# A change to a kernel

A Trainium2 kernel in Tile for eight cores. Each change is traced through the code before it is run; then its result is given, and at the end why.

## The inputs

From the reference program:

~~~python
kernel_name = 'mk_adaln_d1_jaxref_r8_0b6c38'
~~~

The reference program's inputs, by name, type and shape, before any split over the cores:

~~~text
L0_attn_x: bfloat16 [8, 512, 256]
L0_attn_W_Q: bfloat16 [16, 128, 256]
L0_attn_W_K: bfloat16 [16, 128, 256]
L0_attn_W_V: bfloat16 [16, 128, 256]
L0_attn_W_O: bfloat16 [16, 256, 128]
L0_ffn_Wg: bfloat16 [256, 8]
L0_ffn_bg: bfloat16 [8]
L0_ffn_Wgate: bfloat16 [6, 256, 128]
L0_ffn_bgate: bfloat16 [6, 128]
L0_ffn_Wup: bfloat16 [6, 256, 128]
L0_ffn_bup: bfloat16 [6, 128]
L0_ffn_Wdown: bfloat16 [6, 128, 256]
L0_ffn_bdown: bfloat16 [6, 256]
L0_ffn_Ws_up: bfloat16 [256, 256]
L0_ffn_bs_up: bfloat16 [256]
L0_ffn_Ws_down: bfloat16 [256, 256]
L0_ffn_bs_down: bfloat16 [256]
L0_c: bfloat16 [8, 256]
L0_wmod: bfloat16 [256, 1536]
~~~

## The kernel

This version passes the check below.

~~~python
import math
import concourse.bass as bass
import concourse.tile as tile
from concourse import mybir
from concourse.libnrt import ArmIdentity, get_dma_mask_from_physical
F32 = mybir.dt.float32
BF = mybir.dt.bfloat16
ACT = mybir.ActivationFunctionType
ALU = mybir.AluOpType
AX = mybir.AxisListType
POOL = mybir.EngineType.Pool
NH, DH, D, S = 16, 128, 256, 512
NT = 4
NE, H = 6, 128
SCALE = 1.0 / math.sqrt(DH)
EPS = 1e-5
def input_shard_spec():
    b = ("core_a", "core_b", "hbm")
    return {"L0_attn_x": (b, None, None), "L0_c": (b, None)}
def kernel(tc: tile.TileContext, ins: dict, outs: list) -> None:
    nc = tc.nc
    out = outs[0]
    x = ins["L0_attn_x"]
    with (
        tc.sbuf_pool(name="const", bufs=1) as cst,
        tc.sbuf_pool(name="work", bufs=3) as wk,
        tc.psum_pool(name="ps", bufs=8) as ps,
    ):
        xs = cst.tile([128, NT, D], BF, name="xs")
        rows = cst.tile([14, 128], BF, name="rows")
        wmod = cst.tile([128, 2, 6 * D], BF, name="wmod")
        wq = cst.tile([128, NH, D], BF, name="wq")
        wk_ = cst.tile([128, NH, D], BF, name="wk")
        wv = cst.tile([128, NH, D], BF, name="wv")
        wo = cst.tile([128, NH, 2, 128], BF, name="wo")
        wg = cst.tile([128, 2, 8], BF, name="wg")
        bg = cst.tile([1, 8], BF, name="bg")
        wga = cst.tile([128, 2, NE, H], BF, name="wga")
        wup = cst.tile([128, 2, NE, H], BF, name="wup")
        wsu = cst.tile([128, 2, 2 * H], BF, name="wsu")
        wdn = cst.tile([128, NE + 2, D], BF, name="wdn")
        bdn = cst.tile([8, D], BF, name="bdn")
        xr = x[0].rearrange("(t p) d -> p t d", p=128)
        cT = cst.tile([128, 2], BF, name="cT")
        nc.sync.dma_start(out=xs[:, 0:2, :], in_=xr[:, 0:2, :])
        nc.scalar.dma_start(out=xs[:, 2:4, :], in_=xr[:, 2:4, :])
        nc.scalar.dma_start(out=cT[:], in_=ins["L0_c"][0].rearrange("(k p) -> p k", p=128))
        wmr = ins["L0_wmod"].rearrange("(k p) n -> p k n", p=128)
        wqr = ins["L0_attn_W_Q"].rearrange("h e d -> e h d")
        wkr = ins["L0_attn_W_K"].rearrange("h e d -> e h d")
        wvr = ins["L0_attn_W_V"].rearrange("h e d -> e h d")
        wor = ins["L0_attn_W_O"].rearrange("h (p k) e -> p h k e", k=2)
        def load_qkv(a, b):
            nc.sync.dma_start(out=wq[:, a:b], in_=wqr[:, a:b])
            nc.sync.dma_start(out=wk_[:, a:b], in_=wkr[:, a:b])
            nc.sync.dma_start(out=wv[:, a:b], in_=wvr[:, a:b])
        nc.sync.dma_start(out=wq[:, 0:2], in_=wqr[:, 0:2])
        nc.sync.dma_start(out=wmod[:, :, 0:2 * D], in_=wmr[:, :, 0:2 * D])
        nc.sync.dma_start(out=wk_[:, 0:2], in_=wkr[:, 0:2])
        nc.sync.dma_start(out=wv[:, 0:2], in_=wvr[:, 0:2])
        load_qkv(2, 4)
        nc.sync.dma_start(out=wmod[:, :, 2 * D:], in_=wmr[:, :, 2 * D:])
        nc.sync.dma_start(out=wo[:, 0:4], in_=wor[:, 0:4])
        for a in range(4, 16, 4):
            load_qkv(a, a + 4)
            nc.sync.dma_start(out=wo[:, a:a + 4], in_=wor[:, a:a + 4])
            if a == 4:
                nc.sync.dma_start(out=rows[0:6, :], in_=ins["L0_ffn_bgate"][:, :])
                nc.sync.dma_start(out=rows[6:12, :], in_=ins["L0_ffn_bup"][:, :])
                nc.sync.dma_start(out=rows[12:14, :], in_=ins["L0_ffn_bs_up"][:].rearrange("(a b) -> a b", a=2))
        nc.sync.dma_start(out=wg[:], in_=ins["L0_ffn_Wg"].rearrange("(k p) n -> p k n", p=128))
        nc.sync.dma_start(out=bg[:], in_=ins["L0_ffn_bg"][None, :])
        for k in range(2):
            nc.sync.dma_start(out=wga[:, k], in_=ins["L0_ffn_Wgate"].rearrange("n (k p) h -> k p n h", p=128)[k])
            nc.sync.dma_start(out=wup[:, k], in_=ins["L0_ffn_Wup"].rearrange("n (k p) h -> k p n h", p=128)[k])
        nc.sync.dma_start(out=wsu[:], in_=ins["L0_ffn_Ws_up"].rearrange("(k p) n -> p k n", p=128))
        nc.sync.dma_start(out=wdn[:, 0:NE], in_=ins["L0_ffn_Wdown"].rearrange("n p d -> p n d"))
        nc.sync.dma_start(out=wdn[:, NE:], in_=ins["L0_ffn_Ws_down"].rearrange("(n p) d -> p n d", p=128))
        ident = cst.tile([128, 128], BF, name="ident")
        nc.gpsimd.memset(ident[:], 1.0)
        nc.gpsimd.affine_select(ident[:], ident[:], [[1, 128]], ALU.is_equal, 0.0, base=0, channel_multiplier=-1)
        mhalf = cst.tile([128, NT], F32, name="mhalf")
        nc.gpsimd.memset(mhalf[:], -0.5)
        nc.gpsimd.memset(bdn[:], 0.0)
        nc.sync.dma_start(out=bdn[0:6, :], in_=ins["L0_ffn_bdown"][:, :])
        nc.sync.dma_start(out=bdn[6:7, :], in_=ins["L0_ffn_bs_down"][None, :])
        ones = cst.tile([128, 128], BF, name="ones")
        nc.vector.memset(ones[:], 1.0)
        shift = cst.tile([128, 1], F32, name="shift")
        nc.vector.memset(shift[:], -18.0)
        V = cst.tile([128, NT, NH, 130], BF, name="V")
        sel = cst.tile([8, NE, 128], BF, name="sel")
        def layernorm(src, tiles, dst_bf, name):
            ln_apply(src, tiles, dst_bf, ln_stats(src, tiles, name))
        def ln_stats(src, tiles, name):
            n = len(tiles)
            st = wk.tile([128, n, 6], F32, name="st" + name, tag="st")
            mv = wk.tile([128, n, 2], F32, name="mv" + name, tag="mv")
            rs = wk.tile([128, n], F32, name="rs" + name, tag="rs")
            for i, t in enumerate(tiles):
                nc.vector.bn_stats(st[:, i, :], src[:, t, :])
                nc.vector.bn_aggr(mv[:, i, :], st[:, i, :])
            nc.vector.tensor_scalar(rs[:], mv[:, :, 1], EPS, None, ALU.add)
            nc.gpsimd.tensor_tensor(rs[:], rs[:], mhalf[:, 0:n], ALU.pow)
            return mv, rs
        def ln_apply(src, tiles, dst_bf, stats):
            mv, rs = stats
            for i, t in enumerate(tiles):
                nc.vector.tensor_scalar(dst_bf[:, i, :], src[:, t, :], mv[:, i, 0:1], rs[:, i:i + 1],
                                        ALU.subtract, ALU.mult)
        sc_e = cst.tile([128, 2], F32, name="sc_e")
        sc_r = cst.tile([128, 2], F32, name="sc_r")
        sc_f = cst.tile([128, 2], F32, name="sc_f")
        scT = cst.tile([128, 2, 3], BF, name="scT")
        mod = cst.tile([128, 12], F32, name="mod")
        diag = cst.tile([128, 4, 128], BF, name="diag")
        gb = cst.tile([128, D], BF, name="gb")
        rt = cst.tile([128, 14], F32, name="rt")
        def silu_c():
            nc.scalar.activation(sc_e[:], cT[:], ACT.Exp, scale=-1.0)
            nc.vector.tensor_scalar(sc_e[:], sc_e[:], 1.0, None, ALU.add)
            nc.vector.reciprocal(sc_r[:], sc_e[:])
            nc.vector.tensor_tensor(scT[:, :, 0], cT[:], sc_r[:], ALU.mult)
        def mod_h():
            m_ps = ps.tile([128, 4], F32, name="m_psh", tag="b")
            for j in range(4):
                for k in range(2):
                    nc.tensor.matmul(m_ps[:, j:j + 1], wmod[:, k, j * 128:(j + 1) * 128], scT[:, k, 0:1],
                                     start=(k == 0), stop=(k == 1 and j < 2))
                if j >= 2:
                    nc.tensor.matmul(m_ps[:, j:j + 1], ones[0:1, :], ones[0:1, 0:1], start=False, stop=True)
            nc.vector.tensor_copy(mod[:, 0:4], m_ps[:])
        def silu_split():
            nc.vector.tensor_tensor(sc_f[:], cT[:], sc_r[:], ALU.mult)
            for i in range(3):
                if i:
                    nc.vector.tensor_copy(scT[:, :, i], sc_f[:])
                if i < 2:
                    nc.vector.tensor_tensor(sc_f[:], sc_f[:], scT[:, :, i], ALU.subtract)
        def mod_rest():
            m_ps = ps.tile([128, 8, 3], F32, name="m_psr", tag="b")
            for j in range(4, 12):
                for k in range(2):
                    if j < 6:
                        w = wmod[:, k, 2 * D:3 * D].rearrange("a (p j) -> a j p", j=2)[:, j - 4, :]
                    else:
                        c = (j + 4 if j < 8 else j - 2) * 128
                        w = wmod[:, k, c:c + 128]
                    nc.tensor.matmul(m_ps[:, j - 4, :], w, scT[:, k, :], start=(k == 0), stop=(k == 1))
            nc.vector.tensor_reduce(mod[:, 4:12], m_ps[:], AX.X, ALU.add)
            sg = cst.tile([128, 4], F32, name="gsign")
            m = mod[:, 4:8]
            nc.vector.tensor_scalar(sg[:], m, 0.0, 2.0, ALU.is_ge, ALU.mult)
            nc.vector.tensor_scalar(sg[:], sg[:], -1.0, None, ALU.add)
            nc.vector.tensor_tensor(m, m, sg[:], ALU.mult)
            nc.vector.tensor_scalar(m, m, 0.25, None, ALU.max)
            nc.vector.tensor_tensor(m, m, sg[:], ALU.mult)
            for k in range(4):
                nc.vector.tensor_scalar(diag[:, k, :], ident[:], mod[:, 4 + k:5 + k], None, ALU.mult)
            nc.vector.tensor_scalar(mod[:, 10:12], mod[:, 10:12], 1.0, None, ALU.add)
        def gb_row():
            g_ps = ps.tile([128, D], F32, name="g_ps", tag="b")
            for k in range(2):
                nc.tensor.matmul(g_ps[:, k * 128:(k + 1) * 128], ones[:], diag[:, 2 + k, :], start=True, stop=True)
            nc.vector.tensor_copy(gb[:], g_ps[:])
            rt_ps = ps.tile([128, 14], BF, name="rt_ps", tag="b")
            nc.tensor.transpose(rt_ps[:], rows[:], ident[0:14, 0:14])
            nc.vector.tensor_copy(rt[:], rt_ps[:])
        hn = cst.tile([128, NT, D], BF, name="hn")
        hT = cst.tile([128, 2, S], BF, name="hT")
        wdg = wdn
        bdg = bdn
        def LN1_a():
            layernorm(xs, [0, 1], hn, "1a")
            layernorm(xs, [2, 3], hn[:, 2:4, :], "1b")
        def LN1_b():
            for hf in range(2):
                c = slice(hf * 256, hf * 256 + 256)
                tps = [ps.tile([128, 256], BF, name=f"tp{k}{hf}", tag="b") for k in range(2)]
                for k in range(2):
                    for i in range(2):
                        nc.tensor.transpose(tps[k][:, i * 128:(i + 1) * 128], hn[:, hf * 2 + i, k * 128:(k + 1) * 128],
                                            ident[:])
                nc.scalar.activation(hT[:, 0, c], tps[0][:], ACT.Identity, bias=mod[:, 0:1], scale=mod[:, 2:3])
                nc.vector.tensor_scalar(hT[:, 1, c], tps[1][:], mod[:, 3:4], mod[:, 1:2], ALU.mult, ALU.add)
        WT = cst.tile([128, NH, 3, 2, 128], BF, name="WT")
        WoT = cst.tile([128, NH, D], BF, name="WoT")
        QT = cst.tile([128, NH, S], BF, name="QT")
        KT = cst.tile([128, NH, S], BF, name="KT")
        zT = cst.tile([128, NH, S], BF, name="zT")
        def weights(h):
            tp = ps.tile([128, 6, 128], BF, name=f"wt{h}", tag="b")
            for m, w in enumerate((wq, wk_, wv)):
                for k in range(2):
                    nc.tensor.transpose(tp[:, m * 2 + k, :], w[:, h, k * 128:(k + 1) * 128], ident[:])
            if h < 2:
                nc.scalar.activation(WT[:, h], tp[:], ACT.Copy)
            else:
                nc.vector.tensor_copy(WT[:, h], tp[:])
        def weights_o(h):
            tp = ps.tile([128, 2, 128], F32, name=f"wot{h}", tag="b")
            for k in range(2):
                nc.tensor.matmul(tp[:, k, :], wo[:, h, k, :], diag[:, k, :], start=True, stop=True)
            nc.vector.tensor_copy(WoT[:, h, :].rearrange("e (p k) -> e k p", k=2), tp[:])
        def proj(h):
            for m, dst, eng in ((0, QT, "a"), (1, KT, "a")):
                p_ps = ps.tile([128, S], F32, name=f"qk{h}_{m}", tag="b")
                for k in range(2):
                    nc.tensor.matmul(p_ps[:], WT[:, h, m, k, :], hT[:, k, :], start=(k == 0), stop=(k == 1))
                if eng == "a":
                    nc.scalar.activation(dst[:, h, :], p_ps[:], ACT.Copy)
                else:
                    nc.vector.tensor_copy(dst[:, h, :], p_ps[:])
        def projv(h):
            for t2 in range(2):
                p_ps = ps.tile([128, 2, 2, 128], F32, name=f"v{h}_{t2}", tag="b")
                for i in range(2):
                    t = t2 * 2 + i
                    for k in range(2):
                        nc.tensor.matmul(p_ps[:, i], hT[:, k, t * 128:(t + 1) * 128], WT[:, h:h + 2, 2, k, :],
                                         start=(k == 0), stop=(k == 1))
                nc.scalar.activation(V[:, t2 * 2:t2 * 2 + 2, h:h + 2, 0:128], p_ps[:], ACT.Copy)
        rls = cst.tile([128, NH, NT], F32, name="rls")
        pts = {}
        zs = {}
        def scores(h, half):
            q0 = half * 256
            for bi, kts in enumerate([[0, 1]] if half == 0 else [[0, 1], [2, 3]]):
                n = 512 if (half == 1 and bi == 0) else 384
                s_ps = ps.tile([128, n], F32, name=f"s{h}_{half}_{bi}", tag="b")
                P = wk.tile([128, n], BF, name=f"p{h}_{half}_{bi}", tag=f"P{n}_{bi}", bufs=4)
                off = 0
                for kt in kts:
                    lo = max(q0, kt * 128)
                    w = q0 + 256 - lo
                    nc.tensor.matmul(s_ps[:, off:off + w], KT[:, h, kt * 128:(kt + 1) * 128], QT[:, h, lo:lo + w],
                                     start=True, stop=True)
                    for t in range(lo // 128, half * 2 + 2):
                        pts[(h, kt, t)] = P[:, off + t * 128 - lo:off + t * 128 - lo + 128]
                    off += w
                nc.scalar.activation(P[:], s_ps[:], ACT.Exp, bias=shift[:], scale=SCALE)
                if n == 384:
                    dg = P[:].rearrange("p (a b) -> p a b", a=3)[:, 0::2, :]
                    nc.gpsimd.affine_select(dg, dg, [[0, 2], [1, 128]], ALU.is_ge, 0.0, base=0, channel_multiplier=-1)
        def pv(h, half):
            z_ps = ps.tile([128, 2, 130], F32, name=f"z{h}_{half}", tag="b")
            for i in range(2):
                t = half * 2 + i
                for kt in range(t + 1):
                    nc.tensor.matmul(z_ps[:, i, 0:129], pts.pop((h, kt, t)), V[:, kt, h, 0:129], start=(kt == 0), stop=(kt == t))
            rl = rls[:, h, half * 2:half * 2 + 2]
            nc.vector.reciprocal(rl, z_ps[:, :, 128])
            z = wk.tile([128, 2, 128], BF, name=f"zz{h}_{half}", tag="zz", bufs=3)
            nc.vector.tensor_tensor(z[:], z_ps[:, :, 0:128], rl[:, :, None].broadcast_to([128, 2, 128]), ALU.mult)
            zs[(h, half)] = z
        def ztrans(h, half):
            t_ps = ps.tile([128, 256], BF, name=f"zt{h}_{half}", tag="b")
            z = zs.pop((h, half))
            for i in range(2):
                nc.tensor.transpose(t_ps[:, i * 128:(i + 1) * 128], z[:, i, :], ident[:])
            nc.vector.tensor_copy(zT[:, h, half * 256:half * 256 + 256], t_ps[:])
        acc = {}
        def wout(h, half):
            if h == 0:
                acc[half] = ps.tile([128, 2, D], F32, name=f"o{half}", tag="b")
            for i in range(2):
                t = half * 2 + i
                nc.tensor.matmul(acc[half][:, i, :], zT[:, h, t * 128:(t + 1) * 128], WoT[:, h, :],
                                 start=(h == 0 and i == 0), stop=(h == NH - 1), skip_group_check=True)
            if h == NH - 1:
                for i in range(2):
                    t = half * 2 + i
                    nc.vector.tensor_tensor(x2[:, t, :], acc[half][:, i, :], xs[:, t, :], ALU.add)
        x2 = cst.tile([128, NT, D], F32, name="x2")
        ws = [cst.tile([128, 2, 8], BF, name=f"w{i}") for i in range(2)]
        for i in range(2):
            nc.vector.memset(ws[i][:], 1.0)
        h2T_ = [cst.tile([128, 2, 256], BF, name=f"h2T{i}") for i in range(2)]
        hid_ = [cst.tile([128, NE + 2, 256], BF, name=f"hid{i}") for i in range(2)]
        wT_ = [cst.tile([8, 256], BF, name=f"wT{i}") for i in range(2)]
        st2, h2Ts, wTs = {}, {}, {}
        def ln2_stats(half):
            st2[half] = ln_stats(x2, [half * 2, half * 2 + 1], f"2{half}")
            h2Ts[half] = h2T_[half]
        def ln2_norm(half):
            hn2 = wk.tile([128, 2, D], BF, name=f"hn2_{half}", tag="hn2", bufs=2)
            ln_apply(x2, [half * 2, half * 2 + 1], hn2, st2[half])
            st2[half] = hn2, h2T_[half]
        def ln2_a(half):
            ln2_stats(half)
            ln2_norm(half)
        def ln2_b(half):
            hn2, h2T = st2[half]
            for k in range(2):
                tp = ps.tile([128, 2, 256], BF, name=f"tp2{half}_{k}", tag="b")
                for i in range(2):
                    nc.tensor.transpose(tp[:, k, i * 128:(i + 1) * 128], hn2[:, i, k * 128:(k + 1) * 128], ident[:])
                if k == 0:
                    nc.scalar.activation(h2T[:, k, :], tp[:, k, :], ACT.Identity, bias=mod[:, 8:9], scale=mod[:, 10:11])
                else:
                    nc.vector.tensor_scalar(h2T[:, k, :], tp[:, k, :], mod[:, 11:12], mod[:, 9:10], ALU.mult, ALU.add)
        def router_a(half):
            h2T = h2Ts[half]
            gt_ps = ps.tile([128, 2, 8], F32, name=f"gt{half}", tag="b")
            for i in range(2):
                for k in range(2):
                    nc.tensor.matmul(gt_ps[:, i, :], h2T[:, k, i * 128:(i + 1) * 128], wg[:, k, :],
                                     start=(k == 0), stop=False)
                nc.tensor.matmul(gt_ps[:, i, :], ones[0:1, :], bg[:], start=False, stop=True)
            gl = wk.tile([128, 2, 8], F32, name=f"gl{half}", tag="gl")
            srt = wk.tile([128, 2, 8], F32, name=f"srt{half}", tag="srt")
            msk = wk.tile([128, 2, 8], F32, name=f"msk{half}", tag="msk")
            sm = wk.tile([128, 2], F32, name=f"sm{half}", tag="sm")
            for i in range(2):
                nc.vector.max(srt[:, i, :], gt_ps[:, i, :])
            nc.vector.tensor_tensor(gl[:], gt_ps[:], srt[:, :, 0:1].broadcast_to([128, 2, 8]), ALU.subtract)
            nc.scalar.activation(gl[:], gl[:], ACT.Tanh, scale=0.5)
            nc.vector.tensor_tensor(msk[:], gt_ps[:], srt[:, :, 5:6].broadcast_to([128, 2, 8]), ALU.is_ge)
            st2[half] = gl, msk, sm
        def router_c(half):
            gl, msk, sm = st2[half]
            nc.vector.scalar_tensor_tensor(msk[:], gl[:], 1.0, msk[:], ALU.add, ALU.mult)
            nc.vector.tensor_scalar(gl[:], gl[:], -1.0, 1.0, ALU.mult, ALU.add)
            nc.vector.reciprocal(gl[:], gl[:])
            nc.vector.tensor_tensor(gl[:], msk[:], gl[:], ALU.mult)
            nc.vector.tensor_reduce(sm[:], gl[:], AX.X, ALU.add)
            nc.vector.reciprocal(sm[:], sm[:])
            nc.vector.tensor_tensor(ws[half][:, :, 0:6], gl[:, :, 0:6], sm[:, :, None].broadcast_to([128, 2, 6]), ALU.mult)
        def router_b(half):
            w = ws[half]
            w_ps = ps.tile([8, 256], BF, name=f"wps{half}", tag="b")
            for i in range(2):
                nc.tensor.transpose(w_ps[:, i * 128:(i + 1) * 128], w[:, i, :], ident[:])
            wT = wT_[half]
            nc.vector.tensor_copy(wT[:], w_ps[:])
            wTs[half] = wT
        y = hn
        fst = {}
        def ffn_gu(half, n, later=None):
            if n == 0:
                fst[half] = hid_[half]
            hid, h2T = fst[half], h2Ts[half]
            gu = ps.tile([128, 2, 256], F32, name=f"gu{half}_{n}", tag="b")
            if n < NE:
                for j, w in enumerate((wga, wup)):
                    for k in range(2):
                        nc.tensor.matmul(gu[:, j], w[:, k, n, :], h2T[:, k, :], start=(k == 0), stop=(k == 1))
                sg = wk.tile([128, 256], BF, name=f"sg{half}_{n}", tag="sg")
                nc.scalar.activation(sg[:], gu[:, 0], ACT.Silu, bias=rt[:, n:n + 1])
                def product():
                    nc.vector.scalar_tensor_tensor(hid[:, n, :], gu[:, 1], rt[:, 6 + n:7 + n], sg[:], ALU.add, ALU.mult)
                if later is None:
                    product()
                else:
                    later.append(product)
            else:
                for j in range(2):
                    for k in range(2):
                        nc.tensor.matmul(gu[:, j], wsu[:, k, j * 128:(j + 1) * 128], h2T[:, k, :],
                                         start=(k == 0), stop=(k == 1))
                for j in range(2):
                    nc.scalar.activation(hid[:, NE + j, :], gu[:, j], ACT.Silu, bias=rt[:, 12 + j:13 + j])
        def ffn_w(half, n):
            wb = ps.tile([128, 2, 256], F32, name=f"wb{half}_{n}", tag="b")
            for j in range(2):
                nc.tensor.matmul(wb[:, j], sel[:, n + j, :], wTs[half][:], start=True, stop=True)
            wbs = wk.tile([128, 2, 256], BF, name=f"wbs{half}_{n}", tag="wbs", bufs=3)
            nc.scalar.activation(wbs[:], wb[:], ACT.Copy)
            h = fst[half][:, n:n + 2, :]
            nc.vector.tensor_tensor(h, h, wbs[:], ALU.mult)
        def ffn_down(half, i):
            hid, wT = fst[half], wTs[half]
            y_ps = ps.tile([128, D], F32, name=f"y{half}_{i}", tag="b")
            order = [NE, NE + 1] + list(range(NE))
            for n in order:
                nc.tensor.matmul(y_ps[:], hid[:, n, i * 128:(i + 1) * 128], wdg[:, n, :], start=(n == NE), stop=False)
            nc.tensor.matmul(y_ps[:], wT[:, i * 128:(i + 1) * 128], bdg[:], start=False, stop=True)
            nc.vector.tensor_tensor(y[:, half * 2 + i, :], y_ps[:], x2[:, half * 2 + i, :], ALU.add)
        def row_check():
            ok = wk.tile([128, 2, NH * NT], BF, name="ok", tag="ok", bufs=1)
            r = rls[:].rearrange("p a b -> p (a b)")
            nc.gpsimd.tensor_scalar(ok[:, 0], r, 1e-22, None, ALU.is_ge)
            nc.gpsimd.tensor_scalar(ok[:, 1], r, 1e22, None, ALU.is_le)
            return ok
        def row_total(ok):
            c_ps = ps.tile([1, 2 * NH * NT], F32, name="c_ps", tag="b")
            nc.tensor.matmul(c_ps[:], ones[:, 0:1], ok[:].rearrange("p a b -> p (a b)"), start=True, stop=True)
            flag = cst.tile([1, 1], mybir.dt.int32, name="flag")
            with nc.allow_low_precision("an exact integer count"):
                nc.vector.tensor_reduce(flag[:], c_ps[:], AX.X, ALU.add)
            return flag
        def safe_attention():
            with tc.For_i(0, NH) as h:
                hs = bass.ds(h, 1)
                for t in range(NT):
                    n = (t + 1) * 128
                    s_ps = ps.tile([128, n], F32, name=f"fs{t}", tag="b")
                    nc.tensor.matmul(s_ps[:], QT[:, hs, t * 128:n], KT[:, hs, 0:n], start=True, stop=True)
                    sm = x2[:, t % 2 * 2:t % 2 * 2 + 2, :].rearrange("p a b -> p (a b)")
                    nc.scalar.activation(sm[:, 0:n], s_ps[:], ACT.Copy, scale=SCALE)
                    nc.gpsimd.affine_select(sm[:, n - 128:n], sm[:, n - 128:n], [[-1, 128]], ALU.is_ge, -1e9, base=0,
                                            channel_multiplier=1)
                    mx = wk.tile([128, 2], F32, name=f"fmx{t}", tag="fmx", bufs=1)
                    nc.vector.tensor_reduce(mx[:, 0:1], sm[:, 0:n], AX.X, ALU.max)
                    nc.vector.tensor_scalar(sm[:, 0:n], sm[:, 0:n], mx[:, 0:1], None, ALU.subtract)
                    nc.scalar.activation(sm[:, 0:n], sm[:, 0:n], ACT.Exp, accum_out=mx[:, 1:2])
                    nc.vector.reciprocal(mx[:, 1:2], mx[:, 1:2])
                    P = wk.tile([128, S], BF, name=f"fp{t}", tag="P512_0", bufs=4)
                    nc.vector.tensor_scalar(P[:, 0:n], sm[:, 0:n], mx[:, 1:2], None, ALU.mult)
                    t_ps = ps.tile([128, n], BF, name=f"ft{t}", tag="b")
                    for kt in range(t + 1):
                        nc.tensor.transpose(t_ps[:, kt * 128:(kt + 1) * 128], P[:, kt * 128:(kt + 1) * 128], ident[:])
                    PT = wk.tile([128, S], BF, name=f"fpt{t}", tag="P512_0", bufs=4)
                    nc.vector.tensor_copy(PT[:, 0:n], t_ps[:])
                    z_ps = ps.tile([128, 128], F32, name=f"fz{t}", tag="b")
                    for kt in range(t + 1):
                        nc.tensor.matmul(z_ps[:], V[:, kt, hs, 0:128], PT[:, kt * 128:(kt + 1) * 128],
                                         start=(kt == 0), stop=(kt == t))
                    nc.vector.tensor_copy(zT[:, hs, t * 128:n], z_ps[:])
        def redo():
            safe_attention()
            for half in range(2):
                for h in range(NH):
                    wout(h, half)
                ln2_a(half)
                ln2_b(half)
                if half == 0:
                    router_a(0)
                    router_c(0)
                    router_b(0)
                    for n in range(NE + 1):
                        ffn_gu(0, n)
                    for n in range(0, NE, 2):
                        ffn_w(0, n)
        def prep_ffn(n):
            if n < NE + 2:
                nc.gpsimd.tensor_tensor(wdg[:, n], wdn[:, n], gb[:], ALU.mult)
            else:
                nc.gpsimd.tensor_tensor(bdg[:], bdn[:], gb[0:8, :], ALU.mult)
        gath = cst.tile([128, 7, NT, D], BF, name="gath")
        def warm(name, n, cols=256):
            d_ps = ps.tile([128, cols], F32, name="warm" + name, tag="b")
            for i in range(n):
                nc.tensor.matmul(d_ps[:].rearrange("p (a b) -> p a b", b=128), ones[:],
                                 ones[:, None, :].broadcast_to([128, cols // 128, 128]), start=True, stop=True)
        def at(f, h, *a):
            if 0 <= h < NH:
                f(h, *a)
        nc.gpsimd.memset(V[:, :, 0:2, 128:130], 1.0)
        with tc.manual_schedule(engines={mybir.EngineType.PE, POOL}):
            silu_c()
            LN1_a()
            warm("a", 21)
            weights(0)
            weights(1)
            mod_h()
            warm("b", 4)
            LN1_b()
            nc.gpsimd.memset(V[:, :, 2:NH, 128:130], 1.0)
            warm("d", 4)
            proj(0)
            projv(0)
            silu_split()
            weights(2)
            proj(1)
            mod_rest()
            for h in range(NH + 5):
                at(weights, h + 3)
                at(weights_o, h - 2)
                at(scores, h, 0)
                if h % 2 == 1:
                    at(projv, h + 1)
                at(pv, h - 1, 0)
                at(proj, h + 2)
                at(ztrans, h - 2, 0)
                at(wout, h - 4, 0)
                if h == 1:
                    nc.gpsimd.memset(sel[:], 1.0)
                if h == 2:
                    nc.gpsimd.affine_select(sel[:], sel[:], [[1, NE], [0, 128]], ALU.is_equal, 0.0, base=0,
                                            channel_multiplier=-1)
                if h == 5:
                    gb_row()
                if 8 <= h < 17:
                    prep_ffn(h - 8)
                if h >= NH:
                    at(scores, h - NH, 1)
                    at(pv, h - NH - 2, 1)
                    at(ztrans, h - NH - 3, 1)
            ln2_a(0)
            for h in range(5, NH + 1):
                at(scores, h, 1)
                at(pv, h - 2, 1)
                at(ztrans, h - 3, 1)
                at(wout, h - 5, 1)
                if h == 9:
                    ln2_b(0)
                if h == 11:
                    router_a(0)
                    router_c(0)
                if h == 14:
                    router_b(0)
        with tc.manual_schedule(engines={mybir.EngineType.PE, POOL, mybir.EngineType.DVE, mybir.EngineType.Activation}):
            ffn_gu(0, 0)
            wout(12, 1)
            pv(15, 1)
            ztrans(14, 1)
            ffn_gu(0, 1)
            wout(13, 1)
            ztrans(15, 1)
            ok = row_check()
            wout(14, 1)
            ffn_gu(0, 2)
            wout(15, 1)
            ffn_w(0, 0)
            ln2_stats(1)
            ffn_gu(0, 3)
            ffn_w(0, 2)
            ffn_gu(0, 4)
            ln2_norm(1)
            ffn_gu(0, 5)
            flag = row_total(ok)
            ffn_gu(0, 6)
            warm("c", 8)
            ln2_b(1)
            ffn_w(0, 4)
            warm("e", 4)
        total = nc.values_load(flag[0:1, 0:1], min_val=0, max_val=256 * NH * NT,
                               skip_runtime_bounds_check_because="two tests of 128 * NH * NT rows")
        with tc.If(total != 256 * NH * NT, preferred_fallthrough_block=False):
            redo()
        with tc.manual_schedule(engines={mybir.EngineType.PE, POOL, mybir.EngineType.DVE, mybir.EngineType.Activation}):
            ffn_gu(1, 0)
            router_a(1)
            ffn_down(0, 0)
            ffn_gu(1, 1)
            ffn_gu(1, 2)
            router_c(1)
            ffn_gu(1, 3)
            ffn_gu(1, 4)
            router_b(1)
            ffn_gu(1, 5)
            ffn_w(1, 0)
            ffn_w(1, 2)
            ffn_down(0, 1)
            ffn_gu(1, 6)
            ffn_w(1, 4)
            for i in range(2):
                ffn_down(1, i)
        arms = [ArmIdentity(k, n=128) for k in range(128)]
        by_logical = {a.logical: a.pa for a in arms}
        pieces = [(0, 1), (1, 2), (2, 3), (3, 4)]
        with tc.collective(replica_groups=[list(range(8))], shared_outs=[gath[:]], sems=len(pieces)) as cc:
            for arm in tc.SwitchCoreId([POOL, mybir.EngineType.SP], n=128):
                r = arm.logical % 8
                base = arm.logical - r
                dst = by_logical[base]
                for (t0, t1), recv in zip(pieces, cc.sems):
                    if r == 0:
                        inc = sum(bin(get_dma_mask_from_physical(by_logical[base + k].phys, dst.phys)).count("1")
                                  for k in range(1, 8))
                        cc.wait_entry_barrier(synchronizes=[gath[:, :, t0:t1, :]])
                        cc.wait_inc(recv, inc, acquire=[gath[:, :, t0:t1, :]])
                        nc.sync.dma_start(out=out[0, t0 * 128:t1 * 128].rearrange("(t p) d -> p t d", p=128),
                                          in_=y[:, t0:t1, :])
                        for t in range(t0, t1):
                            nc.sync.dma_start(out=out[1:8, t * 128:(t + 1) * 128].rearrange("r p d -> p r d"),
                                              in_=gath[:, :, t, :])
                    else:
                        cc.remote_dma(gath[:, r - 1, t0:t1, :], y[:, t0:t1, :], remote_sem=recv, pid=dst.pnc,
                                      routing_id=dst.rid,
                                      dma_engine_mask=get_dma_mask_from_physical(arm.pa.phys, dst.phys))
~~~

## The check

Each version is built for the chip and then run in the instruction-level simulator with its race detector on. The run must end, and the outputs must be finite and agree with the reference within bounds. A version can fail by a data race, a semaphore race, a deadlock, NaN or inf, wrong values, a read of memory that it has not written, or a refusal by the build. The simulator fills memory that was never written with NaN and refuses most reads of bytes that still belong to an earlier tile. Tile gives a tile its slot at its first write; tiles of one tag take their slots in the order in which the code first writes them, while other ready work may be reordered; a deadlock over slots is found when the kernel is built.

## Change 1, to the kernel above

~~~diff
--- before.py
+++ after.py
@@ -11,6 +11,7 @@
 POOL = mybir.EngineType.Pool
 NH, DH, D, S = 16, 128, 256, 512
 NT = 4
+TS = ((0, 1, 2), (3,))
 NE, H = 6, 128
 SCALE = 1.0 / math.sqrt(DH)
 EPS = 1e-5
@@ -224,98 +225,109 @@
         pts = {}
         zs = {}
         def scores(h, half):
-            q0 = half * 256
-            for bi, kts in enumerate([[0, 1]] if half == 0 else [[0, 1], [2, 3]]):
-                n = 512 if (half == 1 and bi == 0) else 384
+            q0, q1 = TS[half][0] * 128, TS[half][-1] * 128 + 128
+            for bi, kts in enumerate(((0,), (1, 2)) if half == 0 else ((0, 1, 2, 3),)):
+                n = sum(q1 - max(q0, kt * 128) for kt in kts)
                 s_ps = ps.tile([128, n], F32, name=f"s{h}_{half}_{bi}", tag="b")
                 P = wk.tile([128, n], BF, name=f"p{h}_{half}_{bi}", tag=f"P{n}_{bi}", bufs=4)
-                off = 0
+                off, dg = 0, []
                 for kt in kts:
                     lo = max(q0, kt * 128)
-                    w = q0 + 256 - lo
+                    w = q1 - lo
                     nc.tensor.matmul(s_ps[:, off:off + w], KT[:, h, kt * 128:(kt + 1) * 128], QT[:, h, lo:lo + w],
                                      start=True, stop=True)
-                    for t in range(lo // 128, half * 2 + 2):
+                    for t in range(lo // 128, q1 // 128):
                         pts[(h, kt, t)] = P[:, off + t * 128 - lo:off + t * 128 - lo + 128]
+                    if lo == kt * 128:
+                        dg.append(off // 128)
                     off += w
                 nc.scalar.activation(P[:], s_ps[:], ACT.Exp, bias=shift[:], scale=SCALE)
-                if n == 384:
-                    dg = P[:].rearrange("p (a b) -> p a b", a=3)[:, 0::2, :]
-                    nc.gpsimd.affine_select(dg, dg, [[0, 2], [1, 128]], ALU.is_ge, 0.0, base=0, channel_multiplier=-1)
+                d = P[:].rearrange("p (a b) -> p a b", b=128)[:, dg[0]:dg[-1] + 1:max(1, dg[-1] - dg[0]), :]
+                nc.gpsimd.affine_select(d, d, [[0, len(dg)], [1, 128]], ALU.is_ge, 0.0, base=0, channel_multiplier=-1)
+        def group(h, half):
+            if half == 0:
+                return [(h, t) for t in TS[0]], rls[:, h, 0:3], zT[:, h, 0:384]
+            return [(h, 3), (h + 1, 3)], rls[:, h:h + 2, 3], zT[:, h:h + 2, 384:512]
         def pv(h, half):
-            z_ps = ps.tile([128, 2, 130], F32, name=f"z{h}_{half}", tag="b")
-            for i in range(2):
-                t = half * 2 + i
+            items, rl, _ = group(h, half)
+            n = len(items)
+            z_ps = ps.tile([128, n, 130], F32, name=f"z{h}_{half}", tag="b")
+            for i, (g, t) in enumerate(items):
                 for kt in range(t + 1):
-                    nc.tensor.matmul(z_ps[:, i, 0:129], pts.pop((h, kt, t)), V[:, kt, h, 0:129], start=(kt == 0), stop=(kt == t))
-            rl = rls[:, h, half * 2:half * 2 + 2]
+                    nc.tensor.matmul(z_ps[:, i, 0:129], pts.pop((g, kt, t)), V[:, kt, g, 0:129], start=(kt == 0),
+                                     stop=(kt == t))
             nc.vector.reciprocal(rl, z_ps[:, :, 128])
-            z = wk.tile([128, 2, 128], BF, name=f"zz{h}_{half}", tag="zz", bufs=3)
-            nc.vector.tensor_tensor(z[:], z_ps[:, :, 0:128], rl[:, :, None].broadcast_to([128, 2, 128]), ALU.mult)
+            z = wk.tile([128, n, 128], BF, name=f"zz{h}_{half}", tag=f"zz{half}", bufs=3)
+            nc.vector.tensor_tensor(z[:], z_ps[:, :, 0:128], rl[:, :, None].broadcast_to([128, n, 128]), ALU.mult)
             zs[(h, half)] = z
         def ztrans(h, half):
-            t_ps = ps.tile([128, 256], BF, name=f"zt{h}_{half}", tag="b")
+            items, _, dst = group(h, half)
+            n = len(items)
+            t_ps = ps.tile([128, n, 128], BF, name=f"zt{h}_{half}", tag="b")
             z = zs.pop((h, half))
-            for i in range(2):
-                nc.tensor.transpose(t_ps[:, i * 128:(i + 1) * 128], z[:, i, :], ident[:])
-            nc.vector.tensor_copy(zT[:, h, half * 256:half * 256 + 256], t_ps[:])
+            for i in range(n):
+                nc.tensor.transpose(t_ps[:, i, :], z[:, i, :], ident[:])
+            nc.vector.tensor_copy(dst.rearrange("p (a b) -> p a b", b=128) if half == 0 else dst, t_ps[:])
         acc = {}
         def wout(h, half):
             if h == 0:
-                acc[half] = ps.tile([128, 2, D], F32, name=f"o{half}", tag="b")
-            for i in range(2):
-                t = half * 2 + i
-                nc.tensor.matmul(acc[half][:, i, :], zT[:, h, t * 128:(t + 1) * 128], WoT[:, h, :],
-                                 start=(h == 0 and i == 0), stop=(h == NH - 1), skip_group_check=True)
+                for t in TS[half][0::2]:
+                    n = min(2, TS[half][-1] + 1 - t)
+                    a = ps.tile([128, n, D], F32, name=f"o{t}", tag="b")
+                    for i in range(n):
+                        acc[t + i] = a[:, i, :], i == 0
+            for t in TS[half]:
+                a, first = acc[t]
+                nc.tensor.matmul(a, zT[:, h, t * 128:(t + 1) * 128], WoT[:, h, :],
+                                 start=(h == 0 and first), stop=(h == NH - 1), skip_group_check=True)
             if h == NH - 1:
-                for i in range(2):
-                    t = half * 2 + i
-                    nc.vector.tensor_tensor(x2[:, t, :], acc[half][:, i, :], xs[:, t, :], ALU.add)
+                for t in TS[half]:
+                    nc.vector.tensor_tensor(x2[:, t, :], acc[t][0], xs[:, t, :], ALU.add)
         x2 = cst.tile([128, NT, D], F32, name="x2")
-        ws = [cst.tile([128, 2, 8], BF, name=f"w{i}") for i in range(2)]
+        TN = [len(t) for t in TS]
+        ws = [cst.tile([128, TN[i], 8], BF, name=f"w{i}") for i in range(2)]
         for i in range(2):
             nc.vector.memset(ws[i][:], 1.0)
-        h2T_ = [cst.tile([128, 2, 256], BF, name=f"h2T{i}") for i in range(2)]
-        hid_ = [cst.tile([128, NE + 2, 256], BF, name=f"hid{i}") for i in range(2)]
-        wT_ = [cst.tile([8, 256], BF, name=f"wT{i}") for i in range(2)]
-        st2, h2Ts, wTs = {}, {}, {}
+        h2T_ = [cst.tile([128, 2, TN[i] * 128], BF, name=f"h2T{i}") for i in range(2)]
+        hid_ = [cst.tile([128, NE + 2, TN[i] * 128], BF, name=f"hid{i}") for i in range(2)]
+        wT_ = [cst.tile([8, TN[i] * 128], BF, name=f"wT{i}") for i in range(2)]
+        st2 = {}
         def ln2_stats(half):
-            st2[half] = ln_stats(x2, [half * 2, half * 2 + 1], f"2{half}")
-            h2Ts[half] = h2T_[half]
+            st2[half] = ln_stats(x2, TS[half], f"2{half}")
         def ln2_norm(half):
-            hn2 = wk.tile([128, 2, D], BF, name=f"hn2_{half}", tag="hn2", bufs=2)
-            ln_apply(x2, [half * 2, half * 2 + 1], hn2, st2[half])
-            st2[half] = hn2, h2T_[half]
+            hn2 = wk.tile([128, TN[half], D], BF, name=f"hn2_{half}", tag=f"hn2{half}", bufs=1)
+            ln_apply(x2, TS[half], hn2, st2[half])
+            st2[half] = hn2
         def ln2_a(half):
             ln2_stats(half)
             ln2_norm(half)
         def ln2_b(half):
-            hn2, h2T = st2[half]
+            hn2, h2T = st2[half], h2T_[half]
+            tps = []
             for k in range(2):
-                tp = ps.tile([128, 2, 256], BF, name=f"tp2{half}_{k}", tag="b")
-                for i in range(2):
-                    nc.tensor.transpose(tp[:, k, i * 128:(i + 1) * 128], hn2[:, i, k * 128:(k + 1) * 128], ident[:])
-                if k == 0:
-                    nc.scalar.activation(h2T[:, k, :], tp[:, k, :], ACT.Identity, bias=mod[:, 8:9], scale=mod[:, 10:11])
-                else:
-                    nc.vector.tensor_scalar(h2T[:, k, :], tp[:, k, :], mod[:, 11:12], mod[:, 9:10], ALU.mult, ALU.add)
+                tp = ps.tile([128, TN[half] * 128], BF, name=f"tp2{half}_{k}", tag="b")
+                tps.append(tp)
+                for i in range(TN[half]):
+                    nc.tensor.transpose(tp[:, i * 128:(i + 1) * 128], hn2[:, i, k * 128:(k + 1) * 128], ident[:])
+            nc.scalar.activation(h2T[:, 0, :], tps[0][:], ACT.Identity, bias=mod[:, 8:9], scale=mod[:, 10:11])
+            nc.vector.tensor_scalar(h2T[:, 1, :], tps[1][:], mod[:, 11:12], mod[:, 9:10], ALU.mult, ALU.add)
         def router_a(half):
-            h2T = h2Ts[half]
-            gt_ps = ps.tile([128, 2, 8], F32, name=f"gt{half}", tag="b")
-            for i in range(2):
+            h2T, n = h2T_[half], TN[half]
+            gt_ps = ps.tile([128, n, 8], F32, name=f"gt{half}", tag="b")
+            for i in range(n):
                 for k in range(2):
                     nc.tensor.matmul(gt_ps[:, i, :], h2T[:, k, i * 128:(i + 1) * 128], wg[:, k, :],
                                      start=(k == 0), stop=False)
                 nc.tensor.matmul(gt_ps[:, i, :], ones[0:1, :], bg[:], start=False, stop=True)
-            gl = wk.tile([128, 2, 8], F32, name=f"gl{half}", tag="gl")
-            srt = wk.tile([128, 2, 8], F32, name=f"srt{half}", tag="srt")
-            msk = wk.tile([128, 2, 8], F32, name=f"msk{half}", tag="msk")
-            sm = wk.tile([128, 2], F32, name=f"sm{half}", tag="sm")
-            for i in range(2):
+            gl = wk.tile([128, n, 8], F32, name=f"gl{half}", tag=f"gl{half}", bufs=1)
+            srt = wk.tile([128, n, 8], F32, name=f"srt{half}", tag=f"srt{half}", bufs=1)
+            msk = wk.tile([128, n, 8], F32, name=f"msk{half}", tag=f"msk{half}", bufs=1)
+            sm = wk.tile([128, n], F32, name=f"sm{half}", tag=f"sm{half}", bufs=1)
+            for i in range(n):
                 nc.vector.max(srt[:, i, :], gt_ps[:, i, :])
-            nc.vector.tensor_tensor(gl[:], gt_ps[:], srt[:, :, 0:1].broadcast_to([128, 2, 8]), ALU.subtract)
+            nc.vector.tensor_tensor(gl[:], gt_ps[:], srt[:, :, 0:1].broadcast_to([128, n, 8]), ALU.subtract)
             nc.scalar.activation(gl[:], gl[:], ACT.Tanh, scale=0.5)
-            nc.vector.tensor_tensor(msk[:], gt_ps[:], srt[:, :, 5:6].broadcast_to([128, 2, 8]), ALU.is_ge)
+            nc.vector.tensor_tensor(msk[:], gt_ps[:], srt[:, :, 5:6].broadcast_to([128, n, 8]), ALU.is_ge)
             st2[half] = gl, msk, sm
         def router_c(half):
             gl, msk, sm = st2[half]
@@ -325,57 +337,49 @@
             nc.vector.tensor_tensor(gl[:], msk[:], gl[:], ALU.mult)
             nc.vector.tensor_reduce(sm[:], gl[:], AX.X, ALU.add)
             nc.vector.reciprocal(sm[:], sm[:])
-            nc.vector.tensor_tensor(ws[half][:, :, 0:6], gl[:, :, 0:6], sm[:, :, None].broadcast_to([128, 2, 6]), ALU.mult)
+            nc.vector.tensor_tensor(ws[half][:, :, 0:6], gl[:, :, 0:6],
+                                    sm[:, :, None].broadcast_to([128, TN[half], 6]), ALU.mult)
         def router_b(half):
-            w = ws[half]
-            w_ps = ps.tile([8, 256], BF, name=f"wps{half}", tag="b")
-            for i in range(2):
-                nc.tensor.transpose(w_ps[:, i * 128:(i + 1) * 128], w[:, i, :], ident[:])
-            wT = wT_[half]
-            nc.vector.tensor_copy(wT[:], w_ps[:])
-            wTs[half] = wT
+            w_ps = ps.tile([8, TN[half] * 128], BF, name=f"wps{half}", tag="b")
+            for i in range(TN[half]):
+                nc.tensor.transpose(w_ps[:, i * 128:(i + 1) * 128], ws[half][:, i, :], ident[:])
+            nc.vector.tensor_copy(wT_[half][:], w_ps[:])
         y = hn
-        fst = {}
-        def ffn_gu(half, n, later=None):
-            if n == 0:
-                fst[half] = hid_[half]
-            hid, h2T = fst[half], h2Ts[half]
-            gu = ps.tile([128, 2, 256], F32, name=f"gu{half}_{n}", tag="b")
+        def ffn_gu(half, n):
+            hid, h2T, N = hid_[half], h2T_[half], TN[half] * 128
+            if half == 0:
+                gu = [ps.tile([128, N], F32, name=f"gu{half}_{n}_{j}", tag="b")[:] for j in range(2)]
+            else:
+                t = ps.tile([128, 2, N], F32, name=f"gu{half}_{n}", tag="b")
+                gu = [t[:, 0], t[:, 1]]
+            for j in range(2):
+                for k in range(2):
+                    w = (wga, wup)[j][:, k, n, :] if n < NE else wsu[:, k, j * 128:(j + 1) * 128]
+                    nc.tensor.matmul(gu[j], w, h2T[:, k, :], start=(k == 0), stop=(k == 1))
             if n < NE:
-                for j, w in enumerate((wga, wup)):
-                    for k in range(2):
-                        nc.tensor.matmul(gu[:, j], w[:, k, n, :], h2T[:, k, :], start=(k == 0), stop=(k == 1))
-                sg = wk.tile([128, 256], BF, name=f"sg{half}_{n}", tag="sg")
-                nc.scalar.activation(sg[:], gu[:, 0], ACT.Silu, bias=rt[:, n:n + 1])
-                def product():
-                    nc.vector.scalar_tensor_tensor(hid[:, n, :], gu[:, 1], rt[:, 6 + n:7 + n], sg[:], ALU.add, ALU.mult)
-                if later is None:
-                    product()
-                else:
-                    later.append(product)
+                sg = wk.tile([128, N], BF, name=f"sg{half}_{n}", tag=f"sg{half}", bufs=2)
+                nc.scalar.activation(sg[:], gu[0], ACT.Silu, bias=rt[:, n:n + 1])
+                nc.vector.scalar_tensor_tensor(hid[:, n, :], gu[1], rt[:, 6 + n:7 + n], sg[:], ALU.add, ALU.mult)
             else:
                 for j in range(2):
-                    for k in range(2):
-                        nc.tensor.matmul(gu[:, j], wsu[:, k, j * 128:(j + 1) * 128], h2T[:, k, :],
-                                         start=(k == 0), stop=(k == 1))
-                for j in range(2):
-                    nc.scalar.activation(hid[:, NE + j, :], gu[:, j], ACT.Silu, bias=rt[:, 12 + j:13 + j])
+                    nc.scalar.activation(hid[:, NE + j, :], gu[j], ACT.Silu, bias=rt[:, 12 + j:13 + j])
         def ffn_w(half, n):
-            wb = ps.tile([128, 2, 256], F32, name=f"wb{half}_{n}", tag="b")
-            for j in range(2):
-                nc.tensor.matmul(wb[:, j], sel[:, n + j, :], wTs[half][:], start=True, stop=True)
-            wbs = wk.tile([128, 2, 256], BF, name=f"wbs{half}_{n}", tag="wbs", bufs=3)
+            m, N = (1, 3)[half], TN[half] * 128
+            wb = ps.tile([128, m, N], F32, name=f"wb{half}_{n}", tag="b")
+            for j in range(m):
+                nc.tensor.matmul(wb[:, j], sel[:, n + j, :], wT_[half][:], start=True, stop=True)
+            wbs = wk.tile([128, m, N], BF, name=f"wbs{half}_{n}", tag="wbs", bufs=3)
             nc.scalar.activation(wbs[:], wb[:], ACT.Copy)
-            h = fst[half][:, n:n + 2, :]
+            h = hid_[half][:, n:n + m, :]
             nc.vector.tensor_tensor(h, h, wbs[:], ALU.mult)
         def ffn_down(half, i):
-            hid, wT = fst[half], wTs[half]
+            hid, wT, t = hid_[half], wT_[half], TS[half][i]
             y_ps = ps.tile([128, D], F32, name=f"y{half}_{i}", tag="b")
             order = [NE, NE + 1] + list(range(NE))
             for n in order:
                 nc.tensor.matmul(y_ps[:], hid[:, n, i * 128:(i + 1) * 128], wdg[:, n, :], start=(n == NE), stop=False)
             nc.tensor.matmul(y_ps[:], wT[:, i * 128:(i + 1) * 128], bdg[:], start=False, stop=True)
-            nc.vector.tensor_tensor(y[:, half * 2 + i, :], y_ps[:], x2[:, half * 2 + i, :], ALU.add)
+            nc.vector.tensor_tensor(y[:, t, :], y_ps[:], x2[:, t, :], ALU.add)
         def row_check():
             ok = wk.tile([128, 2, NH * NT], BF, name="ok", tag="ok", bufs=1)
             r = rls[:].rearrange("p a b -> p (a b)")
@@ -430,7 +434,7 @@
                     router_b(0)
                     for n in range(NE + 1):
                         ffn_gu(0, n)
-                    for n in range(0, NE, 2):
+                    for n in range(NE):
                         ffn_w(0, n)
         def prep_ffn(n):
             if n < NE + 2:
@@ -483,48 +487,57 @@
                     gb_row()
                 if 8 <= h < 17:
                     prep_ffn(h - 8)
-                if h >= NH:
-                    at(scores, h - NH, 1)
-                    at(pv, h - NH - 2, 1)
-                    at(ztrans, h - NH - 3, 1)
+                if h >= NH and h % 2 == 0:
+                    scores(h - NH, 1)
+                    scores(h - NH + 1, 1)
+                    if h - NH >= 2:
+                        pv(h - NH - 2, 1)
             ln2_a(0)
-            for h in range(5, NH + 1):
-                at(scores, h, 1)
-                at(pv, h - 2, 1)
-                at(ztrans, h - 3, 1)
-                at(wout, h - 5, 1)
-                if h == 9:
+            for h in range(6, NH, 2):
+                scores(h, 1)
+                scores(h + 1, 1)
+                pv(h - 2, 1)
+                ztrans(h - 4, 1)
+                if h >= 8:
+                    wout(h - 8, 1)
+                    wout(h - 7, 1)
+                if h == 8:
                     ln2_b(0)
-                if h == 11:
+                if h == 10:
                     router_a(0)
                     router_c(0)
                 if h == 14:
                     router_b(0)
         with tc.manual_schedule(engines={mybir.EngineType.PE, POOL, mybir.EngineType.DVE, mybir.EngineType.Activation}):
+            wout(8, 1)
+            wout(9, 1)
+            ztrans(12, 1)
             ffn_gu(0, 0)
+            pv(14, 1)
+            wout(10, 1)
+            wout(11, 1)
+            ok = row_check()
+            ffn_gu(0, 1)
+            ztrans(14, 1)
             wout(12, 1)
-            pv(15, 1)
-            ztrans(14, 1)
-            ffn_gu(0, 1)
             wout(13, 1)
-            ztrans(15, 1)
-            ok = row_check()
+            ffn_w(0, 0)
+            ffn_gu(0, 2)
             wout(14, 1)
-            ffn_gu(0, 2)
             wout(15, 1)
-            ffn_w(0, 0)
             ln2_stats(1)
+            ffn_w(0, 1)
             ffn_gu(0, 3)
             ffn_w(0, 2)
+            ln2_norm(1)
             ffn_gu(0, 4)
-            ln2_norm(1)
+            flag = row_total(ok)
+            ffn_w(0, 3)
+            ln2_b(1)
             ffn_gu(0, 5)
-            flag = row_total(ok)
+            ffn_w(0, 4)
             ffn_gu(0, 6)
-            warm("c", 8)
-            ln2_b(1)
-            ffn_w(0, 4)
-            warm("e", 4)
+            ffn_w(0, 5)
         total = nc.values_load(flag[0:1, 0:1], min_val=0, max_val=256 * NH * NT,
                                skip_runtime_bounds_check_because="two tests of 128 * NH * NT rows")
         with tc.If(total != 256 * NH * NT, preferred_fallthrough_block=False):
@@ -532,21 +545,20 @@
         with tc.manual_schedule(engines={mybir.EngineType.PE, POOL, mybir.EngineType.DVE, mybir.EngineType.Activation}):
             ffn_gu(1, 0)
             router_a(1)
+            ffn_gu(1, 1)
+            router_c(1)
+            ffn_gu(1, 2)
             ffn_down(0, 0)
-            ffn_gu(1, 1)
-            ffn_gu(1, 2)
-            router_c(1)
             ffn_gu(1, 3)
             ffn_gu(1, 4)
+            ffn_gu(1, 5)
+            ffn_gu(1, 6)
+            ffn_down(0, 1)
             router_b(1)
-            ffn_gu(1, 5)
             ffn_w(1, 0)
-            ffn_w(1, 2)
-            ffn_down(0, 1)
-            ffn_gu(1, 6)
-            ffn_w(1, 4)
-            for i in range(2):
-                ffn_down(1, i)
+            ffn_w(1, 3)
+            ffn_down(0, 2)
+            ffn_down(1, 0)
         arms = [ArmIdentity(k, n=128) for k in range(128)]
         by_logical = {a.logical: a.pa for a in arms}
         pieces = [(0, 1), (1, 2), (2, 3), (3, 4)]
~~~

### Trace

1. Hunks, in order.
 - `TS = ((0, 1, 2), (3,))`: the query tiles split 3 + 1 instead of 2 + 2.
 - `scores`: key groups, `n`, diagonal list `dg`; tags P384_0, P384_1, P512_0.
 - `group`, `pv`, `ztrans`: half 0 covers three tiles of one head, half 1 tile 3 of two heads; tags zz0 and zz1; destinations in `rls` and `zT`.
 - `wout`: accumulators o0, o2, o3.
 - `ws`, `h2T_`, `hid_`, `wT_`, `ln2_*`, `router_*`: sized by `TN`; new tags with `bufs=1`.
 - `ffn_gu`, `ffn_w`, `ffn_down`: half 0 takes two PSUM tiles per step; `m` is 1 or 3.
 - `redo`: `ffn_w(0, n)` for every n.
 - Main loop and second loop: half 1 in pairs.
 - Schedule blocks before and after the `If`: reordered, `warm` calls "c" and "e" removed.

2. `scores`, half 0: q0=0, q1=384. Group (0,): n=384, lo=0, off=0, dg=[0]. Group (1, 2): widths 256 and 128, n=384; kt=1 gives dg 0, then off=256 and kt=2 gives dg 2. The slice 0:3:2 picks blocks 0 and 2, which are the diagonals of tiles 1 and 2. Half 1: q0=384, four widths of 128, n=512; only kt=3 has lo == kt*128, off=384, so dg=[3] and the slice is 3:4:1. Each `pts` slice lands on its block: (1,2) at off 0 + 256 − 128 = 128. The masking is right, and every output fits one bank (at most 512 fp32).

3. `pv` shapes. Half 0: z_ps [128,3,130] fp32 is 1560 bytes, within 2 KiB. Half 1: `rls[:, h:h+2, 3]` is [128,2], matching `z_ps[:, :, 128]`. The (g, t) groups run one after another, each starting with `start=(kt == 0)`. That clear touches bits, not data, and the earlier group in the bank is already complete, so nothing is lost, as the Trainium skill's PSUM page on zero regions describes.

4. P512_0 has four slots. h=16 writes heads 0, 1; h=18 writes 2, 3 and then `pv(0)` frees two; h=20 writes 4, 5 and then `pv(2)`. In the second loop h=6 writes 6, 7 while 4, 5 are live, which makes four, and then `pv(4)`. The last is h=14, then `pv(14)` in the block. The releases always come before the demand, so no wait cycle arises here.

5. Does each half-1 `pv` have a matching `ztrans`? Main loop, added:
 `if h >= NH and h % 2 == 0: scores(h - NH, 1) ... if h - NH >= 2: pv(h - NH - 2, 1)`.
 h runs to 20, so pv(0) at 18 and pv(2) at 20. The removed line `at(ztrans, h - NH - 3, 1)` has no successor there; the remaining `at(ztrans, h - 2, 0)` is half 0 only.
 Second loop, `range(6, NH, 2)` is 6, 8, 10, 12, 14, with `pv(h - 2, 1)` giving 4, 6, 8, 10, 12 and `ztrans(h - 4, 1)` giving 2, 4, 6, 8, 10. The block adds `ztrans(12, 1)` and `ztrans(14, 1)`.
 The list of transposes is 2, 4, 6, 8, 10, 12, 14. `ztrans(0, 1)` is missing; `zs[(0, 1)]` is never popped.

6. Who else writes `zT[:, 0:2, 384:512]`? Half-0 `ztrans` writes `zT[:, h, 0:384]`. `safe_attention` writes `zT[:, hs, t * 128:n]`, but only inside the `If`, after the block, and only when the row count is off. No memset of `zT` is printed. So columns 384 to 511 of heads 0 and 1 have no writer before the first reader.

7. The reader: at h=8, `wout(h - 8, 1)` and `wout(h - 7, 1)`, that is heads 0 and 1, with t=3: `nc.tensor.matmul(a, zT[:, h, 384:512], WoT[:, h, :], ...)`. Its stationary operand is wholly unwritten for both heads. That is NaN fill in the simulator, accumulated into o3, then `x2[:, 3, :]`, LN2, the half-1 FFN and output tile 3. The `If` cannot rescue it: `rls` was written for all heads by `pv`, including pv(0, 1), so the total can be the full count and `redo` is skipped.

8. Earlier refusals: space, in bytes per partition. Large constants: xs 2048, rows 256, wmod 6144, wq/wk/wv 24576, wo 8192, wga and wup 6144, wsu 1024, wdn 4096, bdn 512, ident and ones 512, V 16640, sel 1536, diag 1024, gb 512, hn and hT 4096, WT 24576, WoT 8192, QT/KT/zT 49152, x2 4096, h2T 2048, hid 8192, wT 1024, gath 14336: 188928. Work: P 10240, zz0 2304 + zz1 1536, hn2 2048, wbs 2304, sg 2048: 20480. Small tiles, rounded to 32, come to about 2048. The sum is about 211456, against about 208 KiB usable on the Trainium skill's SBUF page. It fits by roughly 1.5 KiB; the padding makes this tight but not over.

9. Other places. `wout` half 0: o0 holds tiles 0 and 1 with one start, on the first matmul in the bank; tile 1's first matmul meets clear bits and overwrites. o2 and o3 each start themselves. Half 0 ends at h=19, before o3 opens. `ln2_a(0)` follows. `ffn_w(1, 0)` and `ffn_w(1, 3)` cover experts 0 to 5 with 384 columns; half 0 uses six calls. `ffn_w(0, 0)` comes after `ffn_gu(0, 0)` and `router_b(0)`. `ffn_down(0, 0..2)` and `(1, 0)` cover four tiles. PSUM demand stays short-lived, with at most one long accumulator beside two gu tiles. `row_check` follows pv(14), so `rls` is complete. The unread zz1 tile of pair 0 has only its writer, so its slot is freed after it.

10. Weighing. The missing `ztrans(0, 1)` is certain on every schedule and needs no timing. The space total is a smaller risk that the build would meet first. NaN in o3 follows from the unwritten read, so the read itself is the first failure: the forecast is that the matmul of `wout(0, 1)` reads `zT` bytes that were never written. The remaining doubt is whether it is reported as that read or as the NaN it brings.

Verdict before the run: it reads memory that it has not written, or goes out of bounds (chance of passing: 3 in 100).

### Result

The version read memory that it had not written, or went out of bounds.

~~~text
concourse.bass_interp.WorkerFailure: Worker process crashed during simulation: 1 (exit code 1), 2 (exit code 1), 3 (exit code 1), 4 (exit code 1), 5 (exit code 1), 6 (exit code 1), 7 (exit code 1), 8 (exit code 1)
Worker 1 raised RuntimeError: Attempt to read data for sbuf tensor zT_182 (id: 41) accessed memory that's uninitialized
(The other workers' errors are in this exception's `raised`, and on stderr.)
~~~

## Trying a fix

Steps 5 to 7 found this fault. The message's `zT_182` is the tile `zT`, whose columns 384 to 511 of heads 0 and 1 lack `ztrans(0, 1)` before `wout(0, 1)`. Workers 1 to 8 crash alike because all eight cores run that code.

~~~diff
--- before.py
+++ after.py
@@ -493,4 +493,6 @@
                     if h - NH >= 2:
                         pv(h - NH - 2, 1)
+                    if h - NH >= 4:
+                        ztrans(h - NH - 4, 1)
             ln2_a(0)
             for h in range(6, NH, 2):
~~~

At h=20 the new line calls `ztrans(0, 1)` once, after `pv(0, 1)` at h=18 and before `wout(0, 1)`. The transposes then cover pairs 0, 2, up to 14, so all of `zT` is written. It adds one short-lived PSUM tile and no SBUF space; zz1 holds at most two or three tiles. The remaining risk is a fault in the late block or the FFN that the crash hid; a recount of heads, experts and tiles shows none. Chance of passing: 90 in 100.

The patched version passed the check.

The pass confirms that `ztrans(0, 1)` was the missing writer and that the late block and FFN hid no second failure; the patched version was not run on a chip. It cures the fault and gives up no part of the change. The hedge "two or three tiles" is two: pairs 0 and 2, then 2 and 4.

## Why change 1 failed

The rule: the pair consumer may read tile 3 of heads `h` and `h + 1` only after `ztrans(h, 1)` with even `h` has written them. Dropping `at(ztrans, h - NH - 3, 1)` broke it for pair 0.

In the first kernel that line transposed heads 0 and 1 at h=19 and h=20, and the later loop went on from head 2.

A chip would be harmed too (not run): tile 3's accumulator would take in whatever SBUF held.

The trace in hindsight. Step 5 decided it, and steps 6 and 7 closed off other writers and found the reader. The run settles step 10's open doubt: the uninitialized read itself is reported, rather than NaN downstream. Reaching simulation also settles step 8: its total did not stop the build, though the small-tile part was an estimate. The slot counts of step 4 brought no deadlock, and the patched version keeps them. Its pass bears out step 9, which named no second fault.

To carry over. When a software-pipelined schedule is regrouped, here from single heads to pairs, list the indices each stage receives across the prologue loop, main loop and tail block, and check that every consumer's index appears in its producer's list before it.
